# A change to a kernel

A Trainium2 kernel in Tile for eight cores. Each change is traced through the code before it is run; then its result is given, and at the end why.

## The inputs

From the reference program:

~~~python
kernel_name = 'mk_xattn_ffn_d1_seqx_r2_866993'
~~~

The reference program's inputs, by name, type and shape, before any split over the cores:

~~~text
x: bfloat16 [8, 512, 512]
ctx_1024: bfloat16 [8, 77, 512]
L0_xattn_Wq: bfloat16 [512, 512]
L0_xattn_bq: bfloat16 [512]
L0_xattn_Wk: bfloat16 [512, 512]
L0_xattn_bk: bfloat16 [512]
L0_xattn_Wv: bfloat16 [512, 512]
L0_xattn_bv: bfloat16 [512]
L0_ffn_W_qkv: bfloat16 [512, 1536]
L0_ffn_b_qkv: bfloat16 [1536]
L0_ffn_W_gate: bfloat16 [512, 8]
L0_ffn_b_gate: bfloat16 [8]
L0_ffn_W_experts: bfloat16 [8, 512, 512]
L0_ffn_b_experts: bfloat16 [8, 512]
~~~

## The kernel

This version passes the check below.

~~~python
import concourse.bass as bass
from concourse import mybir
from concourse.libnrt import (
    PhysicalAddress,
    get_dma_mask_from_physical,
    logical_to_physical_core_id,
)
from concourse.masks import make_identity
BF = mybir.dt.bfloat16
F32 = mybir.dt.float32
ACT = mybir.ActivationFunctionType
OP = mybir.AluOpType
AX = mybir.AxisListType
ENG = mybir.EngineType
GROUP = [list(range(8))]
CORES = ("core_a", "core_b", "hbm")
D, S, E, H, NE = 512, 512, 77, 16, 8
EPS = 1e-5
def input_shard_spec():
    return {"x": (CORES, None, None), "ctx_1024": (CORES, None, None)}
BOUND = 60.0
def fallback(tc, nc, psum, wk, att, q2T, k2T, vaug, blk, ident, scale):
    qm = wk.tile([128, 128], BF, name="fqm", bufs=1)
    mx = wk.tile([128, 1], F32, name="fmx", bufs=1)
    pr = wk.tile([128, S], BF, name="fpr", bufs=1)
    pT = wk.tile([128, 4, 128], BF, name="fpT", bufs=1)
    ri = wk.tile([128, 1], F32, name="fri", bufs=1)
    with tc.For_i(0, 4, 1) as qt, tc.For_i(0, 4, 1) as g:
        for j in range(4):
            sc = psum.tile([128, S], F32, name="fsc", tag="sc")
            tp = psum.tile([128, 4, 128], BF, name="ftp", tag="po0")
            po = psum.tile([128, 33], F32, name="fpo", tag="po1")
            nc.vector.tensor_scalar(qm[:], q2T[:, bass.ds(g, 1), bass.ds(qt * 128, 128)].squeeze(1), blk[:, j : j + 1], None, OP.mult)
            nc.tensor.matmul(sc[:], qm[:], k2T[:, bass.ds(g, 1), :].squeeze(1), start=True, stop=True)
            nc.vector.tensor_reduce(mx[:], sc[:], axis=AX.X, op=OP.max)
            nc.vector.tensor_scalar(mx[:], mx[:], -scale, None, OP.mult)
            nc.scalar.activation(pr[:], sc[:], ACT.Exp, bias=mx[:], scale=scale)
            for kt in range(4):
                nc.tensor.transpose(tp[:, kt, :], pr[:, kt * 128 : (kt + 1) * 128], ident[:])
            nc.vector.tensor_copy(pT[:], tp[:])
            for kt in range(4):
                nc.tensor.matmul(
                    po[:], pT[:, kt, :], vaug[:, kt, bass.ds(g * 4 + j, 1), :].squeeze(1), start=(kt == 0), stop=(kt == 3)
                )
            nc.vector.reciprocal(ri[:], po[:, 32:33])
            nc.vector.tensor_scalar(
                att[:, bass.ds(qt, 1), bass.ds(g * 128 + j * 32, 32)].squeeze(1), po[:, 0:32], ri[:], None, OP.mult
            )
def kernel(tc, ins, outs):
    nc = tc.nc
    out = outs[0]
    x_d = ins["x"][0]
    ext_d = ins["ctx_1024"][0]
    def wt(ap):
        return ap.rearrange("(t p) f -> p t f", p=128)
    with (
        tc.sbuf_pool(name="const", bufs=1) as cst,
        tc.sbuf_pool(name="wts", bufs=1) as wp,
        tc.sbuf_pool(name="act", bufs=1) as ap_,
        tc.sbuf_pool(name="work", bufs=2) as wk,
        tc.sbuf_pool(name="es", bufs=3) as esp,
    ):
        x = ap_.tile([128, 4, D], BF, name="x")
        xr = wt(x_d)
        for t in range(4):
            (nc.scalar if t == 1 else nc.sync).dma_start(out=x[:, t, :], in_=xr[:, t, :])
        wq = wp.tile([128, 4, D], BF, name="wq")
        wkk = wp.tile([128, 4, D], BF, name="wkk")
        ext = wp.tile([E, D], BF, name="ext")
        wv = wp.tile([128, 4, D], BF, name="wv")
        wqkv = wp.tile([128, 4, 3 * D], BF, name="wqkv")
        wg = wp.tile([128, 4, NE], BF, name="wg")
        we = wp.tile([128, NE, 4, D], BF, name="we")
        rows = wp.tile([12, 128], BF, name="rows")
        bvb = cst.tile([128, D], BF, name="bvb")
        bv2b = cst.tile([128, D], BF, name="bv2b")
        bgb = cst.tile([128, NE], BF, name="bgb")
        bex = cst.tile([NE, D], BF, name="bex")
        ident = cst.tile([128, 128], BF, name="ident")
        make_identity(nc, ident[:])
        nc.sync.dma_start(out=wq[:], in_=wt(ins["L0_xattn_Wq"][:, :]))
        nc.gpsimd.dma_start(out=rows[0:4, :], in_=ins["L0_xattn_bq"][:].rearrange("(a b) -> a b", b=128))
        nc.gpsimd.dma_start(out=rows[4:12, :], in_=ins["L0_ffn_b_qkv"][0 : 2 * D].rearrange("(a b) -> a b", b=128))
        nc.sync.dma_start(out=wkk[:], in_=wt(ins["L0_xattn_Wk"][:, :]))
        nc.sync.dma_start(out=ext[:], in_=ext_d)
        nc.sync.dma_start(out=wv[:], in_=wt(ins["L0_xattn_Wv"][:, :]))
        nc.sync.dma_start(out=bvb[:], in_=ins["L0_xattn_bv"][:].partition_broadcast(128))
        nc.sync.dma_start(out=wg[:], in_=wt(ins["L0_ffn_W_gate"][:, :]))
        nc.sync.dma_start(out=bgb[:], in_=ins["L0_ffn_b_gate"][:].partition_broadcast(128))
        wqkv_d = wt(ins["L0_ffn_W_qkv"][:, :])
        for j in (2, 1, 0):
            nc.sync.dma_start(out=wqkv[:, :, j * D : (j + 1) * D], in_=wqkv_d[:, :, j * D : (j + 1) * D])
        nc.sync.dma_start(out=bv2b[:], in_=ins["L0_ffn_b_qkv"][2 * D : 3 * D].partition_broadcast(128))
        nc.sync.dma_start(out=bex[:], in_=ins["L0_ffn_b_experts"][:, :])
        for e in range(NE):
            nc.sync.dma_start(out=we[:, e], in_=wt(ins["L0_ffn_W_experts"][e]))
        zt = cst.tile([128, S], BF, name="zt")
        nc.vector.memset(zt[:], 0.0)
        negh = cst.tile([128, 4], F32, name="negh")
        nc.vector.memset(negh[:], -0.5)
        iota8 = cst.tile([128, NE], F32, name="iota8")
        nc.gpsimd.iota(iota8[:], pattern=[[1, NE]], base=0, channel_multiplier=0, allow_small_or_imprecise_dtypes=True)
        blk = cst.tile([128, 4], F32, name="blk")
        nc.gpsimd.memset(blk[:], 1.0)
        nc.gpsimd.affine_select(
            out=blk[:], in_=blk[:], pattern=[[-32, 4]], base=0, channel_multiplier=1, compare_op=OP.is_ge, fill=0.0
        )
        nc.gpsimd.affine_select(
            out=blk[:], in_=blk[:], pattern=[[32, 4]], base=31, channel_multiplier=-1, compare_op=OP.is_ge, fill=0.0
        )
        ones = cst.tile([128, 1], F32, name="ones")
        nc.gpsimd.memset(ones[:], 1.0)
        vaug = ap_.tile([128, 4, H, 33], BF, name="vaug")
        nc.gpsimd.memset(vaug[:, :, :, 32:33], 1.0)
        dmy = cst.tile([128, 1], F32, name="dmy")
        xb = ap_.tile([128, 4, D], BF, name="xb", tag="xb")
        x1 = ap_.tile([128, 4, D], BF, name="x1")
        h = ap_.tile([128, 4, D], BF, name="h", tag="h")
        hT = ap_.tile([128, 4, S], BF, name="hT")
        h2 = ap_.tile([128, 4, D], BF, name="h2")
        h2T = ap_.tile([128, 4, S], BF, name="h2T")
        x1b = ap_.tile([128, 4, D], BF, name="x1b", tag="xb")
        att = ap_.tile([128, 4, D], BF, name="att", tag="vtok")
        q2T = ap_.tile([128, 4, S], BF, name="q2T", tag="qT")
        k2T = ap_.tile([128, 4, S], BF, name="k2T", tag="h")
        hs = ap_.tile([128, NE, 4, S], BF, name="hs")
        cb = ap_.tile([128, NE, S], BF, name="cb")
        cT = wk.tile([NE, 4, 128], BF, name="cT", bufs=1)
        flag = wk.tile([1, 1], mybir.dt.int32, name="flag", bufs=1)
        with tc.manual_schedule(engines={ENG.PE, ENG.Activation, ENG.DVE, ENG.Pool}):
            with tc.psum_pool(name="psA", bufs=1) as psA:
                def tpt():
                    return psA.tile([128, 4, 128], BF, name="tp", tag="tp", bufs=2)
                def mmt():
                    return psA.tile([128, S], F32, name="mm", tag="mm", bufs=4)
                nc.scalar.activation(dmy[:], negh[:, 0:1], ACT.Exp)
                wu = mmt()
                for i in range(9):
                    nc.tensor.matmul(wu[:], zt[:, :128], zt[:], start=True, stop=True)
                st = wk.tile([128, 4, 6], F32, name="st", bufs=1)
                mv = wk.tile([128, 4, 2], F32, name="mv", bufs=1)
                sd = wk.tile([128, 4], F32, name="sd", bufs=1)
                xm = wk.tile([128, 1], F32, name="xm", bufs=1)
                rs = wk.tile([128, 4], F32, name="rs", bufs=1)
                wkT = wp.tile([128, 4, D], BF, name="wkT")
                extT = wp.tile([128, 4, E], BF, name="extT")
                bT = cst.tile([128, 12], F32, name="bT")
                def bn(t):
                    nc.vector.bn_stats(st[:, t, :], x[:, t, :])
                def agg(t):
                    nc.vector.bn_aggr(mv[:, t, :], st[:, t, :])
                    nc.vector.tensor_scalar(sd[:, t : t + 1], mv[:, t, 1:2], EPS, None, OP.add)
                def rstd(q):
                    nc.gpsimd.tensor_tensor(rs[:, q], sd[:, q], negh[:, q], OP.pow)
                def norm(t):
                    nc.vector.tensor_scalar(
                        h[:, t, :], x[:, t, :], mv[:, t, 0:1], rs[:, t : t + 1], OP.subtract, OP.mult
                    )
                def warm(n):
                    for _ in range(n):
                        nc.tensor.matmul(wu[:], zt[:, :128], zt[:], start=True, stop=True)
                def transp(src, dstT, t, dve=False):
                    tp = tpt()
                    for c in range(4):
                        nc.tensor.transpose(tp[:, c, :], src[:, t, c * 128 : (c + 1) * 128], ident[:])
                    if dve:
                        nc.vector.tensor_copy(dstT[:, :, t * 128 : (t + 1) * 128], tp[:])
                    else:
                        nc.scalar.copy(dstT[:, :, t * 128 : (t + 1) * 128], tp[:])
                def wk_tr(hh):
                    tp = tpt()
                    for a in range(4):
                        nc.tensor.transpose(tp[:, a, :], wkk[:, a, hh * 128 : (hh + 1) * 128], ident[:])
                    nc.scalar.copy(wkT[:, hh, :], tp[:].rearrange("p a b -> p (a b)"))
                bn(0)
                bn(1)
                jk = wk.tile([128, D], BF, name="jk")
                nc.scalar.activation(jk[:], x[:, 3, :], ACT.Copy, accum_out=xm[:])
                agg(0)
                rstd(slice(0, 1))
                bn(2)
                agg(1)
                rstd(slice(1, 2))
                norm(0)
                transp(h, hT, 0)
                nc.vector.tensor_scalar(mv[:, 3, 0:1], xm[:], 1.0 / D, None, OP.mult)
                nc.vector.tensor_scalar(xm[:], xm[:], -1.0 / D, None, OP.mult)
                jk = wk.tile([128, D], BF, name="jk")
                nc.scalar.activation(jk[:], x[:, 3, :], ACT.Square, bias=xm[:], accum_out=mv[:, 3, 1:2])
                agg(2)
                rstd(slice(2, 3))
                norm(1)
                warm(1)
                transp(h, hT, 1)
                nc.vector.tensor_scalar(sd[:, 3:4], mv[:, 3, 1:2], 1.0 / D, EPS, OP.mult, OP.add)
                rstd(slice(3, 4))
                norm(2)
                norm(3)
                warm(1)
                transp(h, hT, 2)
                tpb = psA.tile([128, 12], BF, name="tpb", tag="tp", bufs=2)
                nc.tensor.transpose(tpb[:], rows[:], ident[:12, :12])
                transp(h, hT, 3, dve=True)
                nc.vector.tensor_copy(bT[:], tpb[:])
                kx = wk.tile([128, 4, E], BF, name="kx", bufs=1)
                qT = ap_.tile([128, 4, S], BF, name="qT", tag="qT")
                for c in range(4):
                    pq = mmt()
                    for a in range(4):
                        nc.tensor.matmul(
                            pq[:], wq[:, a, c * 128 : (c + 1) * 128], hT[:, a, :], start=(a == 0), stop=(a == 3)
                        )
                    nc.vector.tensor_scalar(qT[:, c, :], pq[:], bT[:, c : c + 1], None, OP.add)
                    wk_tr(c)
                    if c == 2:
                        tp = tpt()
                        for a in range(4):
                            nc.tensor.transpose(tp[:, a, :E], ext[:, a * 128 : (a + 1) * 128], ident[:E, :E])
                        nc.scalar.copy(extT[:], tp[:, :, :E])
                pk = psA.tile([128, 4, E], F32, name="pk", tag="mm", bufs=4)
                for hh in range(4):
                    for a in range(4):
                        nc.tensor.matmul(
                            pk[:, hh, :], wkk[:, a, hh * 128 : (hh + 1) * 128], extT[:, a, :],
                            start=(a == 0), stop=(a == 3),
                        )
                nc.scalar.copy(kx[:], pk[:])
                vext = wk.tile([E, D], BF, name="vext", bufs=1)
                vtok = ap_.tile([128, 4, D], BF, name="vtok", tag="vtok")
                sself = wk.tile([128, 4], F32, name="sself", bufs=1)
                mx = wk.tile([128, 4], F32, name="mx", bufs=1)
                nm = wk.tile([128, 4], F32, name="nm", bufs=1)
                e0 = wk.tile([128, 4], F32, name="e0", bufs=1)
                ee = wk.tile([128, 4, E], BF, name="ee", bufs=1)
                ssum = wk.tile([128, 4], F32, name="ssum", bufs=1)
                rr = wk.tile([128, 4], F32, name="rr", bufs=1)
                dg = wk.tile([128, 4, 128], BF, name="dg", bufs=1)
                eT = wk.tile([E, 4, 128], BF, name="eT", bufs=1)
                ps_s = [None, None]
                def scores(i):
                    ps_s[i] = psA.tile([128, 2, E], F32, name="ps_s", tag="ss", bufs=2)
                    pps = []
                    for t in (2 * i, 2 * i + 1):
                        pp = mmt()
                        pps.append(pp)
                        for hh in range(4):
                            lw = qT[:, hh, t * 128 : (t + 1) * 128]
                            nc.tensor.matmul(ps_s[i][:, t % 2, :], lw, kx[:, hh, :], start=(hh == 0), stop=(hh == 3))
                            nc.tensor.matmul(pp[:], lw, wkT[:, hh, :], start=(hh == 0), stop=(hh == 3))
                    return pps
                def self_score(t, pp):
                    jk = wk.tile([128, D], BF, name="jk")
                    nc.vector.tensor_tensor_reduce(
                        out=jk[:], in0=pp[:], in1=h[:, t, :], op0=OP.mult, op1=OP.add, scale=1.0, scalar=0.0,
                        accum_out=sself[:, t : t + 1],
                    )
                def softmax(i):
                    q = slice(2 * i, 2 * i + 2)
                    nc.vector.tensor_reduce(mx[:, q], ps_s[i][:], axis=AX.X, op=OP.max)
                    nc.vector.tensor_tensor(mx[:, q], mx[:, q], sself[:, q], OP.max)
                    nc.vector.tensor_tensor(e0[:, q], sself[:, q], mx[:, q], OP.subtract)
                    nc.vector.tensor_scalar(nm[:, q], mx[:, q], -1.0, None, OP.mult)
                    nc.scalar.activation(e0[:, q], e0[:, q], ACT.Exp)
                    for t in (2 * i, 2 * i + 1):
                        nc.scalar.activation(
                            ee[:, t, :], ps_s[i][:, t % 2, :], ACT.Exp, bias=nm[:, t : t + 1],
                            accum_out=ssum[:, t : t + 1],
                        )
                    for t in (2 * i, 2 * i + 1):
                        nc.vector.tensor_scalar(dg[:, t, :], ident[:], e0[:, t : t + 1], None, OP.mult)
                    nc.vector.tensor_tensor(ssum[:, q], ssum[:, q], e0[:, q], OP.add)
                    nc.vector.reciprocal(rr[:, q], ssum[:, q])
                def e_tr(i):
                    tp = tpt()
                    for t in (2 * i, 2 * i + 1):
                        nc.tensor.transpose(tp[:E, t % 2, :], ee[:, t, :], ident[:])
                    nc.vector.tensor_copy(eT[:, 2 * i : 2 * i + 2, :], tp[:E, 0:2, :])
                def v_tok(t):
                    pv = mmt()
                    for a in range(4):
                        nc.tensor.matmul(
                            pv[:], hT[:, a, t * 128 : (t + 1) * 128], wv[:, a, :], start=(a == 0), stop=(a == 3)
                        )
                    nc.scalar.copy(vtok[:, t, :], pv[:])
                xs = wk.tile([128, 4], F32, name="xs", bufs=1)
                sq = wk.tile([128, 4], F32, name="sq", bufs=1)
                lg = wk.tile([128, 4, NE], F32, name="lg", bufs=1)
                for t in range(4):
                    nc.gpsimd.tensor_tensor(xb[:, t, :], x[:, t, :], bvb[:], OP.add)
                def x1_mm(t):
                    px = mmt()
                    nc.tensor.matmul(px[:], dg[:, t, :], vtok[:, t, :], start=True, stop=False)
                    nc.tensor.matmul(px[:], eT[:, t, :], vext[:], start=False, stop=True)
                    return px
                def x1_ev(t, px):
                    nc.vector.scalar_tensor_tensor(
                        x1[:, t, :], px[:], rr[:, t : t + 1], xb[:, t, :], OP.mult, OP.add,
                        accum_out=xs[:, t : t + 1],
                    )
                def x1_stat(t):
                    nc.vector.tensor_scalar(xs[:, t : t + 1], xs[:, t : t + 1], -1.0 / D, None, OP.mult)
                    jk = wk.tile([128, D], BF, name="jk")
                    nc.scalar.activation(
                        jk[:], x1[:, t, :], ACT.Square, bias=xs[:, t : t + 1], accum_out=sq[:, t : t + 1]
                    )
                def x1_var(t):
                    nc.vector.tensor_scalar(sd[:, t : t + 1], sq[:, t : t + 1], 1.0 / D, EPS, OP.mult, OP.add)
                def x1_norm(t):
                    nc.vector.tensor_scalar(
                        h2[:, t, :], x1[:, t, :], xs[:, t : t + 1], rs[:, t : t + 1], OP.add, OP.mult
                    )
                def x1_bn(t):
                    nc.vector.bn_stats(st[:, t, :], x1[:, t, :])
                def x1_bn_norm(t):
                    nc.vector.tensor_scalar(
                        h2[:, t, :], x1[:, t, :], mv[:, t, 0:1], rs[:, t : t + 1], OP.subtract, OP.mult
                    )
                def gate_mm(i):
                    pg = psA.tile([128, 2, NE], F32, name="pg", tag="ss", bufs=2)
                    for t in (2 * i, 2 * i + 1):
                        for a in range(4):
                            nc.tensor.matmul(
                                pg[:, t % 2, :], h2T[:, a, t * 128 : (t + 1) * 128], wg[:, a, :],
                                start=(a == 0), stop=(a == 3),
                            )
                    return pg
                def gate_ev(i, pg):
                    nc.vector.tensor_tensor(
                        lg[:, 2 * i : 2 * i + 2, :], pg[:], bgb[:].unsqueeze(1).to_broadcast([128, 2, NE]), OP.add
                    )
                def v_ops(pool, t, eng):
                    cell = {}
                    def mm(a):
                        if a == 0:
                            cell["pv"] = pool.tile(
                                [128, D], F32, name="pv2", tag="mm" if pool is psA else "pm", bufs=4 if pool is psA else 2
                            )
                        nc.tensor.matmul(
                            cell["pv"][:], h2T[:, a, t * 128 : (t + 1) * 128], wqkv[:, a, 2 * D :],
                            start=(a == 0), stop=(a == 3),
                        )
                        if a == 3:
                            src = cell["pv"][:].rearrange("p (h d) -> p h d", d=32)
                            if eng is nc.scalar:
                                eng.copy(vaug[:, t, :, 0:32], src)
                            else:
                                eng.tensor_copy(vaug[:, t, :, 0:32], src)
                    return [(lambda a=a: mm(a)) for a in range(4)]
                mq = wk.tile([128, 2, 4], F32, name="mq", bufs=1)
                def qk_ops(pool, c, j, lo=0, hi=S):
                    cell = {}
                    def mm(a):
                        if a == 0:
                            cell["pq"] = pool.tile(
                                [128, S], F32, name="pq2", tag="mm" if pool is psA else "pm", bufs=4 if pool is psA else 2
                            )
                        pq = cell["pq"]
                        nc.tensor.matmul(
                            pq[:, lo:hi], wqkv[:, a, j * D + c * 128 : j * D + (c + 1) * 128], h2T[:, a, lo:hi],
                            start=(a == 0), stop=(a == 3),
                        )
                        if a == 3 and pool is not psA:
                            qk_ev(c, j, pq, lo, hi)
                    return cell, [(lambda a=a: mm(a)) for a in range(4)]
                def qk_ev(c, j, pq, lo, hi):
                    nc.vector.tensor_scalar(
                        (q2T, k2T)[j][:, c, lo:hi], pq[:, lo:hi], bT[:, 4 + 4 * j + c : 5 + 4 * j + c], None, OP.add
                    )
                def qk_abs(c, j):
                    nc.vector.tensor_reduce(
                        mq[:, j, c : c + 1], (q2T, k2T)[j][:, c, :], axis=AX.X, op=OP.max, apply_absolute_value=True
                    )
                pp = scores(0)
                self_score(0, pp[0])
                self_score(1, pp[1])
                softmax(0)
                v_tok(0)
                v_tok(1)
                e_tr(0)
                pe_ = mmt()
                for a in range(4):
                    nc.tensor.matmul(pe_[:E, :], extT[:, a, :], wv[:, a, :], start=(a == 0), stop=(a == 3))
                nc.scalar.copy(vext[:], pe_[:E, :])
                px = [x1_mm(0), x1_mm(1)]
                x1_ev(0, px[0])
                x1_stat(0)
                x1_ev(1, px[1])
                x1_bn(1)
                x1_var(0)
                agg(1)
                rstd(slice(0, 2))
                pp = scores(1)
                self_score(2, pp[0])
                x1_norm(0)
                x1_bn_norm(1)
                self_score(3, pp[1])
                softmax(1)
                v_tok(2)
                v_tok(3)
                transp(h2, h2T, 0)
                e_tr(1)
                px = [x1_mm(2), x1_mm(3)]
                x1_ev(2, px[0])
                x1_stat(2)
                x1_ev(3, px[1])
                x1_bn(3)
                x1_var(2)
                agg(3)
                rstd(slice(2, 4))
                transp(h2, h2T, 1)
                pg0 = gate_mm(0)
                for t in range(2):
                    for f in v_ops(psA, t, nc.scalar):
                        f()
                x1_norm(2)
                x1_bn_norm(3)
                halves = []
                for j in (1, 0):
                    cell, fs = qk_ops(psA, 0, j, 0, 256)
                    for f in fs:
                        f()
                    halves.append((j, cell))
                transp(h2, h2T, 2)
                transp(h2, h2T, 3, dve=True)
                for j, cell in halves:
                    qk_ev(0, j, cell["pq"], 0, 256)
                pg1 = gate_mm(1)
                for j in (0, 1):
                    cell, fs = qk_ops(psA, 0, j, 256, 512)
                    for f in fs:
                        f()
                    qk_ev(0, j, cell["pq"], 256, 512)
                gate_ev(0, pg0)
                gate_ev(1, pg1)
                for t in range(4):
                    nc.gpsimd.tensor_tensor(x1b[:, t, :], x1[:, t, :], bv2b[:], OP.add)
            m8 = wk.tile([128, 4, NE], F32, name="m8", bufs=1)
            i8 = wk.tile([128, 4, NE], mybir.dt.uint32, name="i8", bufs=1)
            i8f = wk.tile([128, 4, 2], F32, name="i8f", bufs=1)
            ge = wk.tile([128, 4, NE], F32, name="ge", bufs=1)
            gs = wk.tile([128, 4], F32, name="gs", bufs=1)
            k0 = wk.tile([128, 4, NE], F32, name="k0", bufs=1)
            k1 = wk.tile([128, 4, NE], F32, name="k1", bufs=1)
            comb = wk.tile([128, 4, NE], BF, name="comb", bufs=1)
            for t in range(4):
                nc.vector.max(m8[:, t, :], lg[:, t, :])
            nc.vector.tensor_tensor(ge[:], lg[:], m8[:, :, 0:1].to_broadcast([128, 4, NE]), OP.subtract)
            for t in range(4):
                nc.vector.max_index(i8[:, t, :], m8[:, t, :], lg[:, t, :])
            nc.vector.tensor_copy(i8f[:], i8[:, :, 0:2])
            iob = iota8[:].unsqueeze(1).to_broadcast([128, 4, NE])
            nc.vector.tensor_tensor(k0[:], iob, i8f[:, :, 0:1].to_broadcast([128, 4, NE]), OP.is_equal)
            nc.vector.tensor_tensor(k1[:], iob, i8f[:, :, 1:2].to_broadcast([128, 4, NE]), OP.is_equal)
            nc.vector.tensor_tensor(k0[:], k0[:], k1[:], OP.add)
            def gate_exp():
                nc.scalar.activation(ge[:], ge[:], ACT.Exp)
            def gate_rest(pool):
                nc.vector.tensor_reduce(gs[:], ge[:], axis=AX.X, op=OP.add)
                nc.vector.reciprocal(gs[:], gs[:])
                nc.vector.tensor_tensor(k0[:], k0[:], ge[:], OP.mult)
                nc.vector.tensor_tensor(comb[:], k0[:], gs[:].unsqueeze(2).to_broadcast([128, 4, NE]), OP.mult)
                tp = pool.tile([128, 4, 128], BF, name="ctp", tag="pm", bufs=2)
                for t in range(4):
                    nc.tensor.transpose(tp[:NE, t, :], comb[:, t, :], ident[:])
                nc.vector.tensor_copy(cT[:], tp[:NE])
                cdram = nc.dram_tensor("cdram", [NE, S], BF)
                nc.sync.dma_start(out=cdram[:, :], in_=cT[:].rearrange("e t s -> e (t s)"))
                nc.sync.dma_start(
                    out=cb[:],
                    in_=cdram[:, :].rearrange("e s -> (e s)").partition_broadcast(128).rearrange("p (e s) -> p e s", e=NE),
                )
            def hs_ev(e):
                nc.vector.tensor_tensor(hs[:, e], h2T[:], cb[:, e, :].unsqueeze(1).to_broadcast([128, 4, S]), OP.mult)
            recv = [ap_.tile([128, 8, D], BF, name=f"recv{t}") for t in range(4)]
            stage = [ap_.tile([128, D], BF, name=f"stage{t}") for t in range(4)]
            scale = 1.0 / (32.0**0.5)
            with tc.psum_pool(name="psB", bufs=1, reuse_waits="tile") as psB:
                state = {"pm": {}}
                def moe_pm(t):
                    if t not in state["pm"]:
                        state["pm"][t] = psB.tile([128, D], F32, name="pm", tag="pm", bufs=2)
                    return state["pm"][t]
                def moe_ops(t, lo=0, hi=D):
                    def bias():
                        nc.tensor.matmul(moe_pm(t)[:, lo:hi], cT[:, t, :], bex[:, lo:hi], start=True, stop=False)
                    def mm(e, a):
                        nc.tensor.matmul(
                            moe_pm(t)[:, lo:hi], hs[:, e, a, t * 128 : (t + 1) * 128], we[:, e, a, lo:hi],
                            start=False, stop=(e == NE - 1 and a == 3),
                        )
                    return [bias] + [(lambda e=e, a=a: mm(e, a)) for e in range(NE) for a in range(4)]
                fill = v_ops(psB, 2, nc.vector) + v_ops(psB, 3, nc.vector)
                for c in range(1, 4):
                    for j in (1, 0):
                        fill += qk_ops(psB, c, j)[1]
                fill += moe_ops(0) + [lambda: guard()] + moe_ops(1)
                done = [0]
                def filler(n):
                    for f in fill[done[0] : done[0] + n]:
                        f()
                    done[0] = min(len(fill), done[0] + n)
                def guard():
                    mp = wk.tile([128, 4], F32, name="mp", bufs=1)
                    mp4 = wk.tile([128, 4, 4], F32, name="mp4", bufs=1)
                    nc.vector.tensor_tensor(mp[:], mq[:, 0, :], mq[:, 1, :], OP.mult)
                    nc.vector.tensor_tensor(
                        mp4[:], mp[:].unsqueeze(2).to_broadcast([128, 4, 4]),
                        blk[:].unsqueeze(1).to_broadcast([128, 4, 4]), OP.mult,
                    )
                    pb = psB.tile([1, 16], F32, name="pb", tag="pm", bufs=2)
                    nc.tensor.matmul(pb[:], ones[:], mp4[:].rearrange("p a b -> p (a b)"), start=True, stop=True)
                    fl = wk.tile([1, 1], F32, name="fl", bufs=1)
                    nc.vector.tensor_reduce(fl[:], pb[:], axis=AX.X, op=OP.max)
                    nc.vector.tensor_scalar(flag[:], fl[:], BOUND / scale, None, OP.is_le)
                po = None
                units = [(g, kt) for g in range(4) for kt in range(4)]
                pend = None
                HS = {4: (0,), 5: (1,), 6: (2, 3), 7: (4,), 8: (5,), 9: (6, 7)}
                ABS = {2: 0, 4: 1, 6: 2, 8: 3}
                FILL = [4, 4, 5, 5] + [6] * 12
                def av(g, kt, es, po, j0, j1):
                    for j in range(j0, j1):
                        for qt in range(4):
                            nc.tensor.matmul(
                                po[qt // 2][:, qt % 2, j, :], es[:, j, qt * 128 : (qt + 1) * 128],
                                vaug[:, kt, 4 * g + j, :],
                                start=(kt == 0 and j == 0 and qt % 2 == 0), stop=(kt == 3), skip_group_check=True,
                            )
                def po_ev(g, po):
                    for i in range(2):
                        ri = wk.tile([128, 2, 4], F32, name="ri")
                        nc.vector.reciprocal(ri[:], po[i][:, :, :, 32])
                        nc.vector.tensor_tensor(
                            att[:, 2 * i : 2 * i + 2, g * 128 : (g + 1) * 128].rearrange("p u (j d) -> p u j d", d=32),
                            po[i][:, :, :, 0:32], ri[:].unsqueeze(3).to_broadcast([128, 2, 4, 32]), OP.mult,
                        )
                for r, (g, kt) in enumerate(units):
                    sc = psB.tile([128, 4, S], F32, name="sc", tag="sc")
                    es = esp.tile([128, 4, S], BF, name="es")
                    for j in range(4):
                        nc.tensor.matmul(
                            sc[:, j, :], k2T[32 * j : 32 * j + 32, g, kt * 128 : (kt + 1) * 128],
                            q2T[32 * j : 32 * j + 32, g, :], start=True, stop=True,
                        )
                    for u in range(2):
                        nc.scalar.activation(
                            es[:, 2 * u : 2 * u + 2, :], sc[:, 2 * u : 2 * u + 2, :], ACT.Exp, scale=scale
                        )
                    if r == 0:
                        gate_exp()
                    if pend:
                        av(*pend, 2, 4)
                        if pend[1] == 3:
                            po_ev(pend[0], pend[3])
                    if kt == 0:
                        po = [psB.tile([128, 2, 4, 33], F32, name=f"po{i}", tag=f"po{i}") for i in range(2)]
                    for e in HS.get(r, ()):
                        hs_ev(e)
                    filler(FILL[r])
                    if r == 1:
                        gate_rest(psB)
                    if r in ABS:
                        qk_abs(ABS[r], 0)
                        qk_abs(ABS[r], 1)
                    if r == 15:
                        safe = nc.values_load(
                            flag[:], min_val=0, max_val=1,
                            skip_runtime_bounds_check_because="the flag is the result of a comparison",
                        )
                    av(g, kt, es, po, 0, 2)
                    pend = (g, kt, es, po)
                av(*pend, 2, 4)
                po_ev(pend[0], pend[3])
                with tc.collective(replica_groups=GROUP, shared_outs=[r[:] for r in recv], sems=5) as cc:
                    def send(i, t, lo, hi):
                        nc.vector.tensor_tensor(stage[t][:, lo:hi], moe_pm(t)[:, lo:hi], x1b[:, t, lo:hi], OP.add)
                        rows_t = out[:, t * 128 : (t + 1) * 128, lo:hi].rearrange("r p d -> p r d")
                        for arm in tc.SwitchCoreId([ENG.Pool, ENG.SP], n=256):
                            me = arm.logical % 8
                            dst = logical_to_physical_core_id(arm.logical - me, arm.node_id_4, trn_type="TRN2")
                            if me:
                                pa = PhysicalAddress.from_phys(dst, node_id=arm.node_id_4)
                                cc.remote_dma(
                                    recv[t][:, me, lo:hi], stage[t][:, lo:hi], remote_sem=cc.sems[i], pid=pa.pnc,
                                    routing_id=pa.rid, dma_engine_mask=get_dma_mask_from_physical(arm.pa.phys, dst),
                                )
                            else:
                                cc.wait_entry_barrier(synchronizes=[recv[t][:, :, lo:hi]])
                                n = sum(
                                    get_dma_mask_from_physical(
                                        logical_to_physical_core_id(arm.logical + r, arm.node_id_4, trn_type="TRN2"), dst
                                    ).bit_count()
                                    for r in range(1, 8)
                                )
                                nc.sync.dma_start(out=rows_t[:, 0, :], in_=stage[t][:, lo:hi])
                                cc.wait_inc(cc.sems[i], n, acquire=[recv[t][:, :, lo:hi]])
                                nc.sync.dma_start(out=rows_t[:, 1:, :], in_=recv[t][:, 1:, lo:hi])
                    with tc.If(safe < 1):
                        fallback(tc, nc, psB, wk, att, q2T, k2T, vaug, blk, ident, scale)
                    for t in range(4):
                        nc.gpsimd.tensor_tensor(x1b[:, t, :], att[:, t, :], x1b[:, t, :], OP.add)
                    filler(len(fill))
                    for t in range(4):
                        if t < 2:
                            send(t, t, 0, D)
                        elif t == 2:
                            for f in moe_ops(2):
                                f()
                            send(2, 2, 0, D)
                        else:
                            for k, (lo, hi) in enumerate(((0, D // 2), (D // 2, D))):
                                state["pm"].pop(3, None)
                                for f in moe_ops(3, lo, hi):
                                    f()
                                send(3 + k, 3, lo, hi)
~~~

## The check

Each version is built for the chip and then run in the instruction-level simulator with its race detector on. The run must end, and the outputs must be finite and agree with the reference within bounds. A version can fail by a data race, a semaphore race, a deadlock, NaN or inf, wrong values, a read of memory that it has not written, or a refusal by the build. The simulator fills memory that was never written with NaN and refuses most reads of bytes that still belong to an earlier tile. Tile gives a tile its slot at its first write; tiles of one tag take their slots in the order in which the code first writes them, while other ready work may be reordered; a deadlock over slots is found when the kernel is built.

## Change 1, to the kernel above

~~~diff
--- before.py
+++ after.py
@@ -173,32 +173,32 @@
                         nc.tensor.transpose(tp[:, a, :], wkk[:, a, hh * 128 : (hh + 1) * 128], ident[:])
                     nc.scalar.copy(wkT[:, hh, :], tp[:].rearrange("p a b -> p (a b)"))
                 bn(0)
-                bn(1)
                 jk = wk.tile([128, D], BF, name="jk")
-                nc.scalar.activation(jk[:], x[:, 3, :], ACT.Copy, accum_out=xm[:])
+                nc.scalar.activation(jk[:], x[:, 1, :], ACT.Copy, accum_out=xm[:])
+                nc.scalar.activation(mv[:, 1, 0:1], xm[:], ACT.Copy, scale=1.0 / D)
+                nc.scalar.activation(xm[:], xm[:], ACT.Copy, scale=-1.0 / D)
+                jk = wk.tile([128, D], BF, name="jk")
+                nc.scalar.activation(jk[:], x[:, 1, :], ACT.Square, bias=xm[:], accum_out=mv[:, 1, 1:2])
+                nc.scalar.activation(sd[:, 1:2], mv[:, 1, 1:2], ACT.Copy, scale=1.0 / D, bias=EPS)
+                bn(2)
                 agg(0)
                 rstd(slice(0, 1))
-                bn(2)
-                agg(1)
-                rstd(slice(1, 2))
+                bn(3)
+                agg(2)
+                rstd(slice(2, 3))
                 norm(0)
                 transp(h, hT, 0)
-                nc.vector.tensor_scalar(mv[:, 3, 0:1], xm[:], 1.0 / D, None, OP.mult)
-                nc.vector.tensor_scalar(xm[:], xm[:], -1.0 / D, None, OP.mult)
-                jk = wk.tile([128, D], BF, name="jk")
-                nc.scalar.activation(jk[:], x[:, 3, :], ACT.Square, bias=xm[:], accum_out=mv[:, 3, 1:2])
-                agg(2)
-                rstd(slice(2, 3))
-                norm(1)
-                warm(1)
-                transp(h, hT, 1)
-                nc.vector.tensor_scalar(sd[:, 3:4], mv[:, 3, 1:2], 1.0 / D, EPS, OP.mult, OP.add)
+                rstd(slice(1, 2))
+                agg(3)
                 rstd(slice(3, 4))
                 norm(2)
+                warm(1)
+                transp(h, hT, 2)
+                norm(1)
+                transp(h, hT, 1)
                 norm(3)
                 warm(1)
-                transp(h, hT, 2)
-                tpb = psA.tile([128, 12], BF, name="tpb", tag="tp", bufs=2)
+                tpb = psA.tile([128, 12], BF, name="tpb", tag="ss", bufs=2)
                 nc.tensor.transpose(tpb[:], rows[:], ident[:12, :12])
                 transp(h, hT, 3, dve=True)
                 nc.vector.tensor_copy(bT[:], tpb[:])
@@ -370,6 +370,10 @@
                     nc.vector.tensor_reduce(
                         mq[:, j, c : c + 1], (q2T, k2T)[j][:, c, :], axis=AX.X, op=OP.max, apply_absolute_value=True
                     )
+                pe_ = mmt()
+                for a in range(4):
+                    nc.tensor.matmul(pe_[:E, :], extT[:, a, :], wv[:, a, :], start=(a == 0), stop=(a == 3))
+                nc.scalar.copy(vext[:], pe_[:E, :])
                 pp = scores(0)
                 self_score(0, pp[0])
                 self_score(1, pp[1])
@@ -377,10 +381,6 @@
                 v_tok(0)
                 v_tok(1)
                 e_tr(0)
-                pe_ = mmt()
-                for a in range(4):
-                    nc.tensor.matmul(pe_[:E, :], extT[:, a, :], wv[:, a, :], start=(a == 0), stop=(a == 3))
-                nc.scalar.copy(vext[:], pe_[:E, :])
                 px = [x1_mm(0), x1_mm(1)]
                 x1_ev(0, px[0])
                 x1_stat(0)
@@ -391,13 +391,18 @@
                 rstd(slice(0, 2))
                 pp = scores(1)
                 self_score(2, pp[0])
+                v_tok(2)
+                self_score(3, pp[1])
                 x1_norm(0)
                 x1_bn_norm(1)
-                self_score(3, pp[1])
+                transp(h2, h2T, 0)
+                transp(h2, h2T, 1)
+                v_tok(3)
                 softmax(1)
-                v_tok(2)
-                v_tok(3)
-                transp(h2, h2T, 0)
+                pg0 = gate_mm(0)
+                vf = v_ops(psA, 0, nc.scalar)
+                for f in vf:
+                    f()
                 e_tr(1)
                 px = [x1_mm(2), x1_mm(3)]
                 x1_ev(2, px[0])
@@ -407,29 +412,29 @@
                 x1_var(2)
                 agg(3)
                 rstd(slice(2, 4))
-                transp(h2, h2T, 1)
-                pg0 = gate_mm(0)
-                for t in range(2):
-                    for f in v_ops(psA, t, nc.scalar):
-                        f()
+                for f in v_ops(psA, 1, nc.scalar):
+                    f()
                 x1_norm(2)
                 x1_bn_norm(3)
                 halves = []
-                for j in (1, 0):
-                    cell, fs = qk_ops(psA, 0, j, 0, 256)
-                    for f in fs:
-                        f()
-                    halves.append((j, cell))
+                for c in range(2):
+                    for j in (1, 0):
+                        cell, fs = qk_ops(psA, c, j, 0, 256)
+                        for f in fs:
+                            f()
+                        halves.append((c, j, cell))
                 transp(h2, h2T, 2)
                 transp(h2, h2T, 3, dve=True)
-                for j, cell in halves:
-                    qk_ev(0, j, cell["pq"], 0, 256)
+                for c, j, cell in halves[:2]:
+                    qk_ev(c, j, cell["pq"], 0, 256)
                 pg1 = gate_mm(1)
                 for j in (0, 1):
                     cell, fs = qk_ops(psA, 0, j, 256, 512)
                     for f in fs:
                         f()
                     qk_ev(0, j, cell["pq"], 256, 512)
+                for c, j, cell in halves[2:]:
+                    qk_ev(c, j, cell["pq"], 0, 256)
                 gate_ev(0, pg0)
                 gate_ev(1, pg1)
                 for t in range(4):
@@ -492,8 +497,9 @@
                 fill = v_ops(psB, 2, nc.vector) + v_ops(psB, 3, nc.vector)
                 for c in range(1, 4):
                     for j in (1, 0):
-                        fill += qk_ops(psB, c, j)[1]
-                fill += moe_ops(0) + [lambda: guard()] + moe_ops(1)
+                        fill += qk_ops(psB, c, j, 256 if c == 1 else 0, S)[1]
+                m1 = moe_ops(1)
+                fill += moe_ops(0) + m1[:10] + [lambda: guard()] + m1[10:]
                 done = [0]
                 def filler(n):
                     for f in fill[done[0] : done[0] + n]:
@@ -516,8 +522,8 @@
                 units = [(g, kt) for g in range(4) for kt in range(4)]
                 pend = None
                 HS = {4: (0,), 5: (1,), 6: (2, 3), 7: (4,), 8: (5,), 9: (6, 7)}
-                ABS = {2: 0, 4: 1, 6: 2, 8: 3}
-                FILL = [4, 4, 5, 5] + [6] * 12
+                ABS = {9: 0, 10: 1, 11: 2, 12: 3}
+                FILL = [5, 5, 6, 6] + [5] * 7 + [6] * 5
                 def av(g, kt, es, po, j0, j1):
                     for j in range(j0, j1):
                         for qt in range(4):
~~~

### Trace

1. The diff, hunk by hunk.
 - Layer-norm prologue: row tile 1 now gets its statistics on ScalarE (`xm`, `mv[:, 1, :]`, `sd[:, 1:2]`), and tiles 2 and 3 use `bn`/`agg`. Transposes run in order 0, 2, 1, 3.
 - `tpb` moves from tag `tp` to tag `ss`.
 - The `pe_`/`vext` block moves ahead of `scores(0)`.
 - `v_tok(2)`, `v_tok(3)`, `transp(h2, ...)`, `gate_mm(0)` and `v_ops` are reordered in psA (tags `mm`, `tp`, `ss`).
 - `halves` grows from two to four `mm` tiles, c = 0 and 1.
 - psB fill: c = 1 does columns 256..511 only, and `guard` moves from before `moe_ops(1)` to after its first ten entries (tag `pm`).
 - `ABS` and `FILL` change.

2. Statistics of tile 1. `accum_out=xm[:]` gives the row sum. `mv[:, 1, 0:1]` takes sum/512 and `xm` takes -sum/512. `Square` with `bias=xm[:]` sums the squared deviations, and `sd[:, 1:2]` becomes that/512 + EPS. Does `rstd(slice(1, 2))` read it before it is written? The producers of `sd[:, 1:2]` precede it in the code, and Tile orders Pool behind ScalarE on that tile. Operands are fp32 `[128,1]` in SBUF, with scale and bias as numbers, which ACTIVATE takes. `bn(3)` precedes `agg(3)` and `bn(2)` precedes `agg(2)`. The removed `bn(1)` leaves `st[:, 1, :]` to be written by `x1_bn(1)` before the later `agg(1)`. All four `mv` and `rs` columns are filled before `norm`.

3. Tag `ss`, two slots, order tpb, ps_s(0), ps_s(1), pg0, pg1. ps_s(1) needs tpb released: `nc.vector.tensor_copy(bT[:], tpb[:])` comes long before. pg0 needs ps_s(0): its readers are in `softmax(0)`. pg1 needs ps_s(1): its readers are in `softmax(1)`, ahead of `gate_mm(1)`. Banks: tp 2 + mm 4 + ss 2 = 8. tpb is BF like `rows`, 24 bytes. No cycle here.

4. Tag `tp`: tiles 0, 2, 1, 3. The third write needs tile 0 copied by `nc.scalar.copy`, which is earlier on ScalarE. ScalarE reaches it after the tile-1 statistics, which need only the DMA of x.

5. `pe_` early: `extT` is evacuated at c == 2 and `wv` comes by DMA, and neither waits on PE work after it. `vext` is written before `x1_mm(0)` reads it. Its `mm` slot comes from the `pq` tiles, read by the `tensor_scalar` into `qT`.

6. Middle of psA, `mm` with four slots. After px(0), px(1): pp2, pp3, v_tok2, v_tok3, v_ops0, px2, px3, v_ops1. v_tok3 needs at most pp2, pp3, v_tok2 and itself. `self_score(3, pp[1])` precedes it on VectorE. `transp(h2, h2T, 0)` follows `x1_norm(0)`, whose inputs `xs` and `rs` are ready. `gate_mm(0)` and `v_ops(psA, 0, ...)` read h2T columns 0..255, and both transposes come earlier. Nothing circular.

7. Four halves: do they starve the second-half `qk_ops`? The four before them (v_ops0, px2, px3, v_ops1) have readers earlier in the code. The four halves then fill all slots, but `for c, j, cell in halves[:2]` reads two before the next two `qk_ops` write. Those take the freed slots, and `halves[2:]` are read after. Tag reuse: k2T over h needs `self_score(3)` done, and q2T over qT needs `scores(1)` done. Both are earlier.

8. Fill indices: v2 0-3, v3 4-7, c1 8-15, c2 16-23, c3 24-31, moe0 32-64, m1[:10] 65-74, guard 75, m1[10:] 76-98. Cumulative FILL: r0 5, r1 10, r2 16, r3 22, r4 27, r5 32, r6 37, r9 52, r11 63, r12 69, r13 75, r14 81, r15 87. c1 is complete at r2 (needed at r4), c2 at r4 (needed r8), c3 at r5 (needed r12). v2 and v3 are complete at r1, before `av` with kt = 2. Column halves of c1 join: 0..255 from psA, 256..511 from psB.

9. MoE reads: r6 runs index 32-36 (bias and e0; hs 0 at r4, cT at r1). r7 runs e1 and e2 a0 (hs 1 at r5, hs 2 at r6). r10 runs up to e5 (hs 5 at r8), r11 e6 and part of e7 (r9). No read before its write. Guard at r14 reads `mq`, and the last `qk_abs` is at r12. `values_load` at r15 comes after guard in the code.

10. Tag `pm` in psB, two slots: `psB.tile([128, D], F32, name="pm", tag="pm", bufs=2)` and `pb = psB.tile([1, 16], F32, name="pb", tag="pm", bufs=2)`. Order of first writes: the v and qk tiles and `ctp`, then pm(0) at index 32, pm(1) at index 65 (the `bias` of `m1`), then pb at index 75. The earlier order was pm(0), pb, pm(1), where pb was drained by `tensor_reduce(fl[:], pb[:], ...)` before pm(1) wanted its slot. Now pm(0) and pm(1) occupy both slots at r12. Who frees one? pm(0) is read only in `send(0, ...)`: `nc.vector.tensor_tensor(stage[t][:, lo:hi], moe_pm(t)[:, lo:hi], x1b[:, t, lo:hi], OP.add)`. pm(1) is read only in `send(1, ...)`, and it still needs matmuls from m1[10:] as well.

11. Could that send be issued ahead of pb? It needs the x1b written by `nc.gpsimd.tensor_tensor(x1b[:, t, :], att[:, t, :], x1b[:, t, :], OP.add)`. That reads `att` after `with tc.If(safe < 1): fallback(...)`, which writes `att`. `safe` is loaded from `flag`, `flag` comes from `fl`, and `fl` from pb. So pb waits for a slot held by pm(0); pm(0) waits for send(0); send(0) waits for the If; the If waits for `flag`; `flag` waits for pb. The cycle is closed by data dependences, so no reordering breaks it. Would pb find space elsewhere? psB is sc 4 banks (4 × 2 KiB), pm 2, po0 1, po1 1, total 8, and the tag has two slots.

12. Remaining: the leftover 87..98 run in `filler(len(fill))`, m1's tail before send(1). The collective is unchanged.

13. Weighing: the prologue, psA reorder, FILL and ABS hold. The third `pm` tile wanted while two are live is a certain cycle, independent of timing, and is met when slots are assigned, before any value could be computed. The forecast is a deadlock over slots, found at build.

Verdict before the run: it deadlocks (chance of passing: 3 in 100).

### Result

The version deadlocked.

~~~text
concourse.bass_interp.DeadlockException: Deadlock detected!
Tile pb_1119 (needed by I-1120, InstMatmult from kernel.py::517) is waiting for a slot of tag 'pm' of pool 'psB' (bufs=2); all of that tag's slots are held by pm_1054, pm_850.
If the tiles on a line above must be live at the same time, raise bufs= for their tag or give some of them another tag.
Core 0, ins I-1122, InstTensorReduce from kernel.py::519 deadlocked waiting for instruction I-1120, InstMatmult from kernel.py::517 to complete in instruction I-1122
Core 0, ins I-1123, InstTensorScalarPtr from kernel.py::520 deadlocked waiting for instruction I-1122, InstTensorReduce from kernel.py::519 to complete in instruction I-1123
Core 0, ins I-1124, InstMatmult from kernel.py::492 deadlocked waiting for instruction I-1120, InstMatmult from kernel.py::517 to start in instruction I-1124
Core 0, ins I-1125, InstMatmult from kernel.py::492 deadlocked waiting for instruction I-1124, InstMatmult from kernel.py::492 to start in instruction I-1125
Core 0, ins I-1126, InstMatmult from kernel.py::492 deadlocked waiting for instruction I-1125, InstMatmult from kernel.py::492 to start in instruction I-1126
Core 0, ins I-1129, InstMatmult from kernel.py::530 deadlocked waiting for instruction I-1128, InstMatmult from kernel.py::492 to start in instruction I-1129
Core 0, ins I-1130, InstMatmult from kernel.py::530 deadlocked waiting for instruction I-1129, InstMatmult from kernel.py::530 to start in instruction I-1130
Core 0, ins I-1131, InstMatmult from kernel.py::530 deadlocked waiting for instruction I-1130, InstMatmu
~~~

## Trying a fix

Steps 10 and 11 found this: pb_1119 is refused a `pm` slot, with pm_850 as pm(0) and pm_1054 as pm(1). The guard must run before pm(1) opens, at index 65 in r12; its `mq` columns must therefore be complete by r11, so `ABS` moves one round earlier.

~~~diff
--- before.py
+++ after.py
@@ -499,6 +499,5 @@
                     for j in (1, 0):
                         fill += qk_ops(psB, c, j, 256 if c == 1 else 0, S)[1]
-                m1 = moe_ops(1)
-                fill += moe_ops(0) + m1[:10] + [lambda: guard()] + m1[10:]
+                fill += moe_ops(0) + [lambda: guard()] + moe_ops(1)
                 done = [0]
                 def filler(n):
@@ -523,5 +522,5 @@
                 pend = None
                 HS = {4: (0,), 5: (1,), 6: (2, 3), 7: (4,), 8: (5,), 9: (6, 7)}
-                ABS = {9: 0, 10: 1, 11: 2, 12: 3}
+                ABS = {8: 0, 9: 1, 10: 2, 11: 3}
                 FILL = [5, 5, 6, 6] + [5] * 7 + [6] * 5
                 def av(g, kt, es, po, j0, j1):
~~~

The order becomes pm(0), pb, pm(1). Only pm(0) is live when pb opens, and the `fl` reduction frees pb's slot for pm(1). The cumulative FILL is 63 after r11 and 69 after r12, so guard runs in r12, after `qk_abs` of column 3 in r11. The fill still has 99 entries, and the c3 tiles end at r5. No space is added. The remaining risk is a fault in the reordered psA part that the build error hid. Chance of passing: 90 in 100.

The patched version passed the check.

The run confirms that the two hunks together pass; neither was tried alone, and the patched version was not run on a chip. The patch cures the slot cycle. It gives up the ten `moe_ops(1)` entries ahead of `guard`, while `guard` still runs in r12, against r11 before the change. "The guard must run before pm(1) opens" holds only while `pb` stays in `pm`; the tag `sc`, freed each round, is another place, untried.

## Why change 1 failed

A slot of a tag stays held until the last reader of its tile has run, since Tile's release of a tile depends on every access to it; the order of first writes comes from the code, as the check states. So a tile of the same tag that the holders' last readers depend on must get its slot before the holders fill the tag, unless `bufs=` is raised or it is given another tag. Before the change, `pb` stood between `pm(0)` and `pm(1)`, and `qk_abs` was done by r8.

On a chip. The build stops while the instructions are being ordered, so no program exists and nothing reaches a chip.

The trace in hindsight. The forecast was right, and for the real cause. Steps 10 and 11 decided it.

Step 2 is false in "All four `mv` and `rs` columns are filled before `norm`". In code order `norm(0)` comes before `rstd(slice(1, 2))`, `agg(3)` and `rstd(slice(3, 4))`; each tile's own columns, the only ones its `norm` reads, are filled before that `norm`. The same step's "Operands are fp32 `[128,1]` in SBUF, with scale and bias as numbers" holds only for the three small copies: the two passes over `x[:, 1, :]` read bf16 rows of 512, and `Square` takes its bias from `xm`.

The fill indices and FILL sums of step 8 recount correctly. The message does not settle what steps 3 to 7 say of the `ss`, `tp` and `mm` order; the patched version keeps those lines and passed, so they close no cycle of their own.

To carry over. When a change reorders the first writes of a tag, count the tiles live at each first write against `bufs`. Where they fill the tag, follow each holder's last reader to see whether it depends on the tile that waits.
